# Ordering of the Pool engine's low-part subtractions in a pipelined group-norm attention kernel

A Trainium2 kernel in raw Bass, reviewed for correctness before it was run.

## The reference

~~~python
import numpy as np
import jax
import jax.numpy as jnp
def _softmax(x, axis=-1):
    return jax.nn.softmax(x, axis=axis)
def _gelu(x):
    return jax.nn.gelu(x, approximate=True)
def _silu(x):
    return jax.nn.silu(x)
def _sigmoid(x):
    return jax.nn.sigmoid(x)
def _layernorm(x, axis=-1, eps=1e-05):
    m = jnp.mean(x, axis=axis, keepdims=True)
    v = jnp.var(x, axis=axis, keepdims=True)
    return (x - m) / jnp.sqrt(v + eps)
def _scatter_add(tgt, idx, src, axis=0):
    return tgt.at[idx].add(src)
def _segment_sum(src, seg, n):
    return jax.ops.segment_sum(src, seg, n)
kernel_name = 'mk_conv_preact_d1_conv_nchw384_r2_6287c4'
def setup_inputs(seed: int=0):
    np.random.seed(seed)
    _w = jnp.asarray
    def _rec_inputs():
        import jax
        import jax.numpy as jnp
        _gk = jax.random.key(seed)
        x = -0.0001538 + 1 * jax.random.normal(jax.random.fold_in(_gk, 1), (16, 192, 32, 32), jnp.float32)
        return x
    x = _rec_inputs()
    def _L0_conv_setup():
        import jax, jax.numpy as jnp
        import numpy as np
        DIM = 192
        DIM_HEAD = 32
        NUM_HEAD = DIM // DIM_HEAD
        SCALE = DIM_HEAD ** (-0.5)
        key = jax.random.key(seed)
        k1, k2, k3, k4 = jax.random.split(key, 4)
        x = jax.random.normal(k1, (16, DIM, 32, 32), dtype=jnp.float32)
        qkv_w = jax.random.normal(k2, (3 * DIM, DIM), dtype=jnp.float32) * DIM ** (-0.5)
        proj_w = jax.random.normal(k3, (DIM, DIM), dtype=jnp.float32) * DIM ** (-0.5)
        proj_b = jax.random.normal(k4, (DIM,), dtype=jnp.float32) * 0.01
        return {'x': x, 'qkv_w': qkv_w, 'proj_w': proj_w, 'proj_b': proj_b}
    _L0_conv_all = _L0_conv_setup()
    _L0_conv_in = {k: v for k, v in _L0_conv_all.items() if k in ('qkv_w', 'proj_w', 'proj_b')}
    del _L0_conv_all
    return {'x': x, 'L0_conv_qkv_w': _L0_conv_in['qkv_w'], 'L0_conv_proj_w': _L0_conv_in['proj_w'], 'L0_conv_proj_b': _L0_conv_in['proj_b']}
def reference(x, L0_conv_qkv_w, L0_conv_proj_w, L0_conv_proj_b):
    import jax
    import jax.numpy as jnp
    def _L0_conv_ref(x, qkv_w, proj_w, proj_b):
        import jax, jax.numpy as jnp
        import numpy as np
        DIM = 192
        DIM_HEAD = 32
        NUM_HEAD = DIM // DIM_HEAD
        SCALE = DIM_HEAD ** (-0.5)
        B, C, H, W = x.shape
        N = H * W
        xt = x.reshape(B, C, N).transpose(0, 2, 1)
        qkv = jnp.einsum('bnc,oc->bno', xt, qkv_w)
        qkv = qkv.reshape(B, N, 3, NUM_HEAD, DIM_HEAD).transpose(2, 0, 3, 1, 4)
        q, k, v = (qkv[0], qkv[1], qkv[2])
        attn = jnp.einsum('bhnd,bhmd->bhnm', q, k) * SCALE
        attn = jax.nn.softmax(attn, axis=-1)
        out = jnp.einsum('bhnm,bhmd->bhnd', attn, v)
        out = out.transpose(0, 2, 1, 3).reshape(B, N, C)
        out = jnp.einsum('bnc,oc->bno', out, proj_w) + proj_b
        return out.transpose(0, 2, 1).reshape(B, C, H, W)
    def _gn(v, G=32, eps=1e-05):
        B_, C_, H_, W_ = v.shape
        g = v.reshape(B_, G, C_ // G, H_, W_)
        m = jnp.mean(g, axis=(2, 3, 4), keepdims=True)
        s = jnp.var(g, axis=(2, 3, 4), keepdims=True)
        return ((g - m) / jnp.sqrt(s + eps)).reshape(v.shape)
    def _ln_c(v, eps=1e-06):
        m = jnp.mean(v, axis=1, keepdims=True)
        s = jnp.var(v, axis=1, keepdims=True)
        return (v - m) / jnp.sqrt(s + eps)
    def _ln_t(v, eps=1e-05):
        m = jnp.mean(v, axis=-1, keepdims=True)
        s = jnp.var(v, axis=-1, keepdims=True)
        return (v - m) / jnp.sqrt(s + eps)
    def _to_tokens(v):
        B_, C_, H_, W_ = v.shape
        return v.reshape(B_, C_, H_ * W_).transpose(0, 2, 1)
    def _from_tokens(t, like):
        B_, C_, H_, W_ = like.shape
        return t.transpose(0, 2, 1).reshape(B_, C_, H_, W_)
    x = x + _L0_conv_ref(_gn(x), L0_conv_qkv_w, L0_conv_proj_w, L0_conv_proj_b)
    return x
_drawn_inputs = setup_inputs
def setup_inputs(seed=0):
    import zlib
    import numpy as np
    out = dict(_drawn_inputs(seed))
    spreads = {}
    factors = {'L0_conv_proj_b': 6.007}
    for name, (base, spread) in spreads.items():
        noise = np.random.default_rng([zlib.crc32(name.encode()), seed]).standard_normal(out[name].shape)
        drawn = base * np.exp(spread * noise) if base else spread * noise
        out[name] = jnp.asarray(drawn.astype(out[name].dtype))
    for name, factor in factors.items():
        out[name] = (out[name] * factor).astype(out[name].dtype)
    return out
~~~

## The kernel before

This version failed with a data race:

~~~text
RaceCondition: Serialization hazard (Pool instruction with Q7 core 4 reading SBUF partitions 64-79 then Pool instruction with Q7 core 0 reading SBUF partitions 64-79): the earlier instruction is Pool instruction #8 and engine Pool is only synchronized with Pool instructions through #7 when the current instruction issues; two Q7 cores both reading, or both writing, the same 16 SBUF partitions at the same time can corrupt data and hang the Pool engine (seen on trn2 hardware). Make the Pool engine wait for the earlier instruction's completion before it issues the current one.
Earlier instruction:
I-8169 :  PL TensorTensor wait:S[xhat_ready]>=4 out=[dt.float16@xhat_a_lo_set:[[2048, 128], [1, 1024]]] in=[dt.float32@xhat_set:[[2048, 128], [1, 1024]], dt.float16@xhat_a_hi_set:[[2048, 128], [1, 1024]]] op=AluOpType.subtract  update:S[xlo_ready]++1
Current instruction:
I-8170 :  PL TensorTensor out=[dt.float16@xhat_b_set+131072:[[2048, 64], [1, 1024]]] in=[dt.float32@xhat_set+132096:[[2048, 64], [1, 1024]], dt.float16@xhat_b_set+131072:[[2048, 64], [1, 1024]]] op=AluOpType.subtract  update:S[xlo_ready]++1
~~~

~~~python
from contextlib import ExitStack
from math import sqrt
import numpy as np
import concourse.bass as bass
from concourse import mybir
F32 = mybir.dt.float32
F16 = mybir.dt.float16
ALU = mybir.AluOpType
ACT = mybir.ActivationFunctionType
AX_X = mybir.AxisListType.X
BATCH = 16
C = 192
H = W = 32
N = H * W
HEADS = 6
D = C // HEADS
GROUPS = 32
GROUP = C // GROUPS
EPS = 1e-5
SCALE = D ** -0.5
P = 128
HALF = 512
HALVES = N // HALF
TILES = N // P
PAIRS = HEADS // 2
SLOTS = PAIRS * TILES
CB = C - P
SCORE_UNITS = 4
SCORE_BANKS = 3
RING = 4
OM = C // 2
STACK = 3 * D
SHIFTED = STACK + 2
SHIFT = 2.0 ** 15
LIMIT = 8192.0
XHAT_MAX = sqrt(GROUP * N)
SHIFT_SLOTS = {1: 2, 9: 0, 17: 1}
MEAN_SLOT, VAR_SLOT = 2, 3
XHAT_SLOTS = (4, 5, 6, 7)
PROJ_SLOTS = (5, 6, 7, 8)
V_SLOTS = (10, 11, 12, 13)
QK_SLOTS = (14, 15, 16, 18, 19, 20)
NORM_SLOTS = {3: 2, 11: 0, 19: 1}
LOAD_SLOT = 8
STATS = 9
XHAT = 4
MOVE = 16
STACK_MOVES = 12
class Step:
    def __init__(self, b, at, misc, odd):
        self.b = b
        self.parity = at % 2
        self.attend = 0 <= at < BATCH
        self.shift_last = self.attend
        self.maxima = 0 <= at + 1 < BATCH
        self.project_in = 0 <= at + 2 < BATCH
        self.tail = 0 <= at - 1 < BATCH
        self.misc = misc
        self.odd = odd
    def uses(self):
        out = []
        for s in range(SLOTS):
            if self.maxima:
                out += [(s, "max", u) for u in range(SCORE_UNITS)]
            if s in SHIFT_SLOTS and (self.shift_last if SHIFT_SLOTS[s] == PAIRS - 1 else self.maxima):
                out.append((s, "shift", SHIFT_SLOTS[s]))
            if self.project_in and s == MEAN_SLOT:
                out.append((s, "mean", 0))
            if self.project_in and s == VAR_SLOT:
                out.append((s, "var", 0))
            if self.tail and s in PROJ_SLOTS:
                out.append((s, "proj", PROJ_SLOTS.index(s)))
            if self.maxima and s in V_SLOTS:
                out.append((s, "v", V_SLOTS.index(s)))
            if self.project_in and s in QK_SLOTS:
                out.append((s, "qk", QK_SLOTS.index(s)))
        return out
    def at_slot(self, s):
        return [(self.misc + n, (self.odd + n) % 2, kind, i)
                for n, (slot, kind, i) in enumerate(self.uses()) if slot == s]
    def ordinal(self, kind, index):
        return self.misc + [(k, i) for _, k, i in self.uses()].index((kind, index))
LOOP_FIRST, LOOP_END = 1, 13
def run_steps(eng, step):
    misc = 0
    for at in range(-2, LOOP_FIRST):
        st = Step(at, at, misc, misc % 2)
        step(st)
        misc += len(st.uses())
    per = len(Step(LOOP_FIRST, LOOP_FIRST, 0, 0).uses())
    with eng.Fori(0, (LOOP_END - LOOP_FIRST) // 2) as i:
        for k in range(2):
            step(Step(2 * i + (LOOP_FIRST + k), LOOP_FIRST + k, 2 * per * i + (misc + per * k),
                      (misc + per * k) % 2))
    misc += per * (LOOP_END - LOOP_FIRST)
    for at in range(LOOP_END, BATCH + 1):
        st = Step(at, at, misc, misc % 2)
        step(st)
        misc += len(st.uses())
def due(count):
    return not isinstance(count, int) or count > 0
def group_norm_attention(nc, x, qkv_wT, proj_wT, proj_b, group_mean, identity, out):
    with ExitStack() as ctx:
        def sb(name, shape, dt):
            return ctx.enter_context(nc.sbuf_tensor(name, shape, dt))
        def psum(name, shape):
            return ctx.enter_context(nc.psum_tensor(name, shape, F32))
        def sem(name):
            return ctx.enter_context(nc.semaphore(name))
        scores_ps = psum("scores_ps", [P, SCORE_BANKS, HALF])
        misc_ps = psum("misc_ps", [P, 2, HALF])
        heads_ps = psum("heads_ps", [P, 2, HALF])
        sums_ps = psum("sums_ps", [P, HALF])
        q_stack = sb("q_stack", [P, 2, HEADS, N], F16)
        k_stack = sb("k_stack", [P, 2, HEADS, N], F16)
        v_sb = sb("v_sb", [P, 2, TILES, C], F32)
        probs = sb("probs", [P, 2, RING, N], F32)
        prob_pairs = sb("prob_pairs", [P, 2, 2, N], F32)
        xhat_a_hi = sb("xhat_a_hi", [P, 2, N], F16)
        xhat_a_lo = sb("xhat_a_lo", [P, 2, N], F16)
        xhat_b = sb("xhat_b", [P, 2, N], F16)
        xhat = sb("xhat", [P, 2, N], F32)
        x_sb = sb("x_sb", [P, 2, N], F32)
        qk_hi = sb("qk_hi", [P, 3, N], F16)
        qk_lo = sb("qk_lo", [P, 3, N], F16)
        heads_out = sb("heads_out", [P, HALF], F32)
        sums_inv = sb("sums_inv", [P, HALF], F32)
        attn = sb("attn", [P, 2, N], F32)
        x_res = sb("x_res", [OM, 2, N], F32)
        y = sb("y", [OM, 2, N], F32)
        w_f32 = sb("w_f32", [P, 2, 3 * C], F32)
        w_hi = sb("w_hi", [P, 2, 3 * C], F16)
        w_lo = sb("w_lo", [P, 2, 3 * C], F16)
        wp = sb("wp", [P, 2, C], F32)
        bias = sb("bias", [OM, 2], F32)
        mean_a = sb("mean_a", [P, 2, P], F32)
        mean_b = sb("mean_b", [CB, 2, P], F32)
        ident = sb("ident", [P, P], F32)
        ones = sb("ones", [P, P], F32)
        ones_v = sb("ones_v", [P, D], F32)
        l1_max = sb("l1_max", [P, 3], F32)
        unscale = sb("unscale", [P, 3], F32)
        rescale = sb("rescale", [P, 3], F32)
        exp_scale = sb("exp_scale", [P, 1], F32)
        half_stats = sb("half_stats", [P, 2, HALVES, 6], F32)
        chan_stats = sb("chan_stats", [P, 2, 2], F32)
        neg_mu = sb("neg_mu", [P, 2], F32)
        mu_off = sb("mu_off", [P, 2], F32)
        mu_off2 = sb("mu_off2", [P, 2], F32)
        chan_var = sb("chan_var", [P, 2], F32)
        var_eps = sb("var_eps", [P, 2], F32)
        minus_half = sb("minus_half", [P, 2], F32)
        rstd = sb("rstd", [P, 2], F32)
        neg_mu_rstd = sb("neg_mu_rstd", [P, 2], F32)
        half_max = sb("half_max", [P, 2, TILES, HALVES], F32)
        neg_max = sb("neg_max", [P, 2 * TILES], F32)
        shift_rows = sb("shift_rows", [2 * TILES, 2, P], F16)
        const_loaded = sem("const_loaded")
        setup = sem("setup")
        l1_ready = sem("l1_ready")
        x_loaded = sem("x_loaded")
        stats_step = sem("stats_step")
        halves_seen = sem("halves_seen")
        rstd_step = sem("rstd_step")
        xhat_ready = sem("xhat_ready")
        xlo_ready = sem("xlo_ready")
        misc_filled = sem("misc_filled")
        misc_freed = sem("misc_freed")
        qk_hi_ready = sem("qk_hi_ready")
        stacked = [sem(f"stacked{p}") for p in range(PAIRS)]
        neg_max_ready = sem("neg_max_ready")
        shift_step = sem("shift_step")
        shift_moved = sem("shift_moved")
        scores_ready = sem("scores_ready")
        probs_ready = sem("probs_ready")
        pairs_added = sem("pairs_added")
        heads_done = sem("heads_done")
        sums_done = sem("sums_done")
        inverted = sem("inverted")
        norm_done = sem("norm_done")
        attn_moved = sem("attn_moved")
        res_loaded = sem("res_loaded")
        y_stored = sem("y_stored")
        block = ctx.enter_context(nc.Block())
        @block.sync
        def _(sp):
            sp.dma_start(w_f32[:, 0, :], qkv_wT[0:P, :]).then_inc(const_loaded, MOVE)
            for r in range(2):
                sp.dma_start(w_f32[CB * r:CB * (r + 1), 1, :], qkv_wT[P:C, :]).then_inc(const_loaded, MOVE)
            sp.dma_start(wp[:, 0, :], proj_wT[0:P, :]).then_inc(const_loaded, MOVE)
            sp.dma_start(wp[0:CB, 1, :], proj_wT[P:C, :]).then_inc(const_loaded, MOVE)
            sp.dma_start(bias[:, :], proj_b).then_inc(const_loaded, MOVE)
            sp.dma_start(ident[:, :], identity).then_inc(const_loaded, MOVE)
            sp.dma_start(mean_a[:, 0, :], group_mean[0:P, 0:P]).then_inc(const_loaded, MOVE)
            sp.dma_start(mean_b[:, 0, :], group_mean[P:C, 0:P]).then_inc(const_loaded, MOVE)
            for r in range(2):
                to = slice(CB * r, CB * (r + 1))
                sp.dma_start(mean_a[:, 1, to], group_mean[0:P, P:C]).then_inc(const_loaded, MOVE)
                sp.dma_start(mean_b[:, 1, to], group_mean[P:C, P:C]).then_inc(const_loaded, MOVE)
            def load_x(j):
                sp.dma_start(x_sb[:, 0, :], x[j, 0:P, :]).then_inc(x_loaded, MOVE)
                for r in range(2):
                    sp.dma_start(x_sb[CB * r:CB * (r + 1), 1, :], x[j, P:C, :]).then_inc(x_loaded, MOVE)
            load_x(0)
            def stack_pair(par, p):
                for h in (2 * p, 2 * p + 1):
                    for stack, row, parts in ((q_stack, D * h, (qk_hi, qk_lo, qk_hi)),
                                              (k_stack, C + D * h, (qk_hi, qk_hi, qk_lo))):
                        for n, part in enumerate(parts):
                            sp.dma_start(stack[D * n:D * (n + 1), par, h, :],
                                         part[row % P:row % P + D, row // P, :]).then_inc(stacked[p], MOVE)
            def step(st):
                b = st.b
                for s in range(SLOTS):
                    if s == 0 and st.maxima and not (isinstance(b, int) and b < -1):
                        if st.tail:
                            sp.wait_ge(scores_ready, SCORE_UNITS * SLOTS * b)
                        stack_pair(1 - st.parity, PAIRS - 1)
                    if s in SHIFT_SLOTS:
                        p = SHIFT_SLOTS[s]
                        last = p == PAIRS - 1
                        if st.shift_last if last else st.maxima:
                            j, par = (b, st.parity) if last else (b + 1, 1 - st.parity)
                            sp.wait_ge(shift_step, 2 * (PAIRS * j + p + 1))
                            for part in range(2):
                                sp.dma_start(
                                    q_stack[STACK + part:STACK + part + 1, par, 2 * p:2 * p + 2, :],
                                    shift_rows[:, part, :]).then_inc(shift_moved, MOVE)
                    if s == 4 and st.tail:
                        sp.dma_start(x_res[:, :, :],
                                     x[b - 1, :, :].rearrange("(t p) n -> p t n", p=OM)).then_inc(res_loaded, MOVE)
                    if s in NORM_SLOTS:
                        p = NORM_SLOTS[s]
                        last = p == PAIRS - 1
                        if st.tail if last else st.attend:
                            j = b - 1 if last else b
                            sp.wait_ge(norm_done, PAIRS * j + p + 1)
                            if p == 0 and st.tail:
                                sp.wait_ge(misc_filled, st.ordinal("proj", 3) + 1)
                            row = 2 * D * p
                            for half in range(HALVES):
                                sp.dma_start(
                                    attn[row % P:row % P + 2 * D, row // P, HALF * half:HALF * (half + 1)],
                                    heads_out[2 * D * half:2 * D * (half + 1), :]).then_inc(attn_moved, MOVE)
                    if s == LOAD_SLOT and st.project_in and not (isinstance(b, int) and b + 3 >= BATCH):
                        sp.wait_ge(xhat_ready, XHAT * (b + 3))
                        load_x(b + 3)
                    if s == PROJ_SLOTS[-1] + 1 and st.tail:
                        sp.wait_ge(misc_freed, st.ordinal("proj", 3) + 1)
                        sp.dma_start(out[b - 1, :, :].rearrange("(t p) n -> p t n", p=OM),
                                     y[:, :, :]).then_inc(y_stored, MOVE)
                    if st.project_in and s in (QK_SLOTS[3] + 1, QK_SLOTS[5] + 1):
                        p = 0 if s == QK_SLOTS[3] + 1 else 1
                        sp.wait_ge(misc_freed, st.ordinal("qk", 3 if p == 0 else 5) + 1)
                        if st.attend:
                            sp.wait_ge(scores_ready, SCORE_UNITS * (SLOTS * b + TILES * (p + 1)))
                        stack_pair(st.parity, p)
            run_steps(sp, step)
            sp.wait_ge(y_stored, MOVE * BATCH)
        @block.tensor
        def _(pe):
            pe.wait_ge(const_loaded, MOVE * 13)
            pe.wait_ge(setup, 3)
            for i in range(3):
                sec = slice(C * i, C * (i + 1))
                pe.matmul(scores_ps[:, i, 0:C], ones[:, :], xhat[:, 0, sec], start=True, stop=False)
                last = pe.matmul(scores_ps[:, i, 0:C], ones[0:CB, :], xhat[0:CB, 1, sec], start=False, stop=True)
            last.then_inc(l1_ready, 1)
            def fill(st, use):
                g, bank, kind, i = use
                ps = misc_ps[:, bank, :]
                if due(g - 1):
                    pe.wait_ge(misc_freed, g - 1)
                if kind == "max":
                    s, (a, half) = i[0], divmod(i[1], 2)
                    p, tile = divmod(s, TILES)
                    par, h = 1 - st.parity, 2 * p + a
                    if tile == 0 and i[1] == 0:
                        pe.wait_ge(stacked[p], MOVE * STACK_MOVES * (st.b + 2))
                    last = pe.matmul(ps, q_stack[0:STACK, par, h, P * tile:P * (tile + 1)],
                                     k_stack[0:STACK, par, h, HALF * half:HALF * (half + 1)],
                                     start=True, stop=True)
                elif kind == "shift":
                    j = st.b if i == PAIRS - 1 else st.b + 1
                    pe.wait_ge(neg_max_ready, PAIRS * j + i + 1)
                    last = pe.transpose(misc_ps[0:2 * TILES, bank, 0:P], neg_max[:, :], ident[:, :])
                elif kind in ("mean", "var"):
                    pe.wait_ge(stats_step, STATS * (st.b + 2) + (6 if kind == "mean" else 9))
                    for t in range(2):
                        per_chan = (chan_stats[:, 0, 0:1], chan_stats[0:CB, 1, 0:1]) if kind == "mean" else \
                            (chan_var[:, 0:1], chan_var[0:CB, 1:2])
                        pe.matmul(misc_ps[:, bank, t:t + 1], mean_a[:, t, :], per_chan[0], start=True, stop=False)
                        last = pe.matmul(misc_ps[:, bank, t:t + 1], mean_b[:, t, :], per_chan[1],
                                         start=False, stop=True)
                elif kind == "qk":
                    t, half = divmod(i, 2)
                    if i == 0:
                        pe.wait_ge(xlo_ready, 2 * (st.b + 3))
                    o, n, par = slice(P * t, P * (t + 1)), slice(HALF * half, HALF * (half + 1)), st.parity
                    pe.matmul(ps, w_hi[:, 0, o], xhat_a_hi[:, par, n], start=True, stop=False)
                    pe.matmul(ps, w_lo[:, 0, o], xhat_a_hi[:, par, n], start=False, stop=False)
                    pe.matmul(ps, w_hi[:, 0, o], xhat_a_lo[:, par, n], start=False, stop=False)
                    pe.matmul(ps, w_hi[:, 1, o], xhat_b[:, par, n], start=False, stop=False)
                    last = pe.matmul(ps, w_lo[0:CB, 1, o], xhat_b[0:CB, par, n], start=False, stop=True)
                elif kind == "v":
                    par, o = 1 - st.parity, slice(2 * C, 3 * C)
                    for t in range(2):
                        n = slice(P * (2 * i + t), P * (2 * i + t + 1))
                        to = misc_ps[:, bank, C * t:C * (t + 1)]
                        pe.matmul(to, xhat_a_hi[:, par, n], w_hi[:, 0, o], start=True, stop=False)
                        pe.matmul(to, xhat_a_hi[:, par, n], w_lo[:, 0, o], start=False, stop=False)
                        pe.matmul(to, xhat_a_lo[:, par, n], w_hi[:, 0, o], start=False, stop=False)
                        pe.matmul(to, xhat_b[:, par, n], w_hi[:, 1, o], start=False, stop=False)
                        last = pe.matmul(to, xhat_b[0:CB, par, n], w_lo[0:CB, 1, o], start=False, stop=True)
                elif kind == "proj":
                    t, half = divmod(i, 2)
                    if i == 0:
                        pe.wait_ge(attn_moved, MOVE * HALVES * PAIRS * st.b)
                    o, n = slice(OM * t, OM * (t + 1)), slice(HALF * half, HALF * (half + 1))
                    pe.matmul(misc_ps[0:OM, bank, :], wp[:, 0, o], attn[:, 0, n], start=True, stop=False)
                    last = pe.matmul(misc_ps[0:OM, bank, :], wp[0:CB, 1, o], attn[0:CB, 1, n],
                                     start=False, stop=True)
                last.then_inc(misc_filled, 1)
            def score(st, s, u):
                p, tile = divmod(s, TILES)
                a, half = divmod(u, 2)
                h, g = 2 * p + a, SCORE_UNITS * (SLOTS * st.b + s) + u
                if tile == 0 and u == 0:
                    pe.wait_ge(shift_moved, MOVE * 2 * (PAIRS * st.b + p + 1))
                if due(g - SCORE_BANKS + 1):
                    pe.wait_ge(probs_ready, g - SCORE_BANKS + 1)
                pe.matmul(scores_ps[:, u_bank(s, u), :],
                          k_stack[0:SHIFTED, st.parity, h, P * tile:P * (tile + 1)],
                          q_stack[0:SHIFTED, st.parity, h, HALF * half:HALF * (half + 1)],
                          start=True, stop=True).then_inc(scores_ready, 1)
            def weigh(b, par, s):
                p, tile = divmod(s, TILES)
                pe.wait_ge(probs_ready, SCORE_UNITS * (SLOTS * b + s + 1))
                if tile == 0 and due(PAIRS * b + p - 1):
                    pe.wait_ge(norm_done, PAIRS * b + p - 1)
                for half in range(HALVES):
                    for a in range(2):
                        at, h = D * (2 * half + a), 2 * p + a
                        last = pe.matmul(heads_ps[at:at + D, (par + p) % 2, :],
                                         v_sb[:, par, tile, D * h:D * (h + 1)],
                                         probs[:, a, s % RING, HALF * half:HALF * (half + 1)],
                                         start=(tile == 0), stop=(tile == TILES - 1))
                last.then_inc(heads_done, 1)
            def count(b, j):
                p, jj = divmod(j, TILES // 2)
                pe.wait_ge(pairs_added, 2 * (SLOTS // 2 * b + j + 1))
                if jj == 0 and due(PAIRS * b + p):
                    pe.wait_ge(norm_done, PAIRS * b + p)
                for half in range(HALVES):
                    for a in range(2):
                        at = D * (2 * half + a)
                        last = pe.matmul(sums_ps[at:at + D, :], ones_v[:, :],
                                         prob_pairs[:, a, j % 2, HALF * half:HALF * (half + 1)],
                                         start=(jj == 0), stop=(jj == TILES // 2 - 1))
                last.then_inc(sums_done, 1)
            pe.wait_ge(setup, SETUP)
            def step(st):
                for s in range(SLOTS):
                    uses = [(g, bank, kind, (s, i) if kind == "max" else i) for g, bank, kind, i in st.at_slot(s)]
                    units = [u for u in uses if u[2] == "max"]
                    others = [u for u in uses if u[2] != "max"]
                    for u in range(SCORE_UNITS):
                        if st.attend:
                            score(st, s, u)
                        if units:
                            fill(st, units[u])
                        if u == 1:
                            if s == 0 and st.tail:
                                weigh(st.b - 1, 1 - st.parity, SLOTS - 1)
                            elif s > 0 and st.attend:
                                weigh(st.b, st.parity, s - 1)
                    if s in (0, 2) and st.tail:
                        count(st.b - 1, SLOTS // 2 - 2 + s // 2)
                    elif s >= 4 and s % 2 == 0 and st.attend:
                        count(st.b, s // 2 - 2)
                    for use in others:
                        fill(st, use)
            run_steps(pe, step)
        @block.scalar
        def _(act):
            def step(st):
                for s in range(SLOTS):
                    if st.attend:
                        for u in range(SCORE_UNITS):
                            a, half = divmod(u, 2)
                            g = SCORE_UNITS * (SLOTS * st.b + s) + u
                            if u == 0 and due(SLOTS * st.b + s - RING + 1):
                                act.wait_ge(heads_done, SLOTS * st.b + s - RING + 1)
                                act.wait_ge(pairs_added, 2 * (SLOTS // 2 * st.b + (s - RING) // 2 + 1))
                            act.wait_ge(scores_ready, g + 1)
                            nc.scalar.activation(probs[:, a, s % RING, HALF * half:HALF * (half + 1)],
                                                 scores_ps[:, u_bank(s, u), :], ACT.Exp,
                                                 scale=exp_scale[:, 0:1]).then_inc(probs_ready, 1)
                    if st.project_in and s in XHAT_SLOTS:
                        k = XHAT_SLOTS.index(s)
                        t, hi = divmod(k, 2)
                        if k == 0:
                            act.wait_ge(rstd_step, 2 * (st.b + 3))
                            if due(2 * (st.b + 2)):
                                act.wait_ge(xlo_ready, 2 * (st.b + 2))
                        to = (xhat[:, t, :], (xhat_a_hi, xhat_b)[t][:, st.parity, :])[hi]
                        nc.scalar.activation(to, x_sb[:, t, :], ACT.Identity, bias=neg_mu_rstd[:, t:t + 1],
                                             scale=rstd[:, t:t + 1]).then_inc(xhat_ready, 1)
                    for g, bank, kind, i in st.at_slot(s):
                        if kind == "qk":
                            t, half = divmod(i, 2)
                            if i == 0 and due(st.b + 2):
                                for p in range(PAIRS):
                                    act.wait_ge(stacked[p], MOVE * STACK_MOVES * (st.b + 2))
                            act.wait_ge(misc_filled, g + 1)
                            nc.scalar.copy(qk_hi[:, t, HALF * half:HALF * (half + 1)],
                                           misc_ps[:, bank, :]).then_inc(qk_hi_ready, 1)
            run_steps(act, step)
        @block.gpsimd
        def _(pool):
            def step(st):
                for s in range(SLOTS):
                    if st.project_in and s == VAR_SLOT:
                        pool.wait_ge(misc_freed, st.ordinal("var", 0) + 1)
                        nc.gpsimd.tensor_tensor(rstd[:, :], var_eps[:, :], minus_half[:, :],
                                                ALU.pow).then_inc(rstd_step, 1)
                        pool.wait_ge(rstd_step, 2 * (st.b + 2) + 1)
                        nc.gpsimd.tensor_tensor(neg_mu_rstd[:, :], neg_mu[:, :], rstd[:, :],
                                                ALU.mult).then_inc(rstd_step, 1)
                    if st.project_in and s == XHAT_SLOTS[-1]:
                        pool.wait_ge(xhat_ready, XHAT * (st.b + 3))
                        nc.gpsimd.tensor_tensor(xhat_a_lo[:, st.parity, :], xhat[:, 0, :],
                                                xhat_a_hi[:, st.parity, :], ALU.subtract).then_inc(xlo_ready, 1)
                        nc.gpsimd.tensor_tensor(xhat_b[CB:P, st.parity, :], xhat[CB:P, 1, :],
                                                xhat_b[CB:P, st.parity, :], ALU.subtract).then_inc(xlo_ready, 1)
                    if st.attend and s % 2 == 1:
                        j = s // 2
                        for a in range(2):
                            pool.wait_ge(probs_ready, SCORE_UNITS * (SLOTS * st.b + s) + 2 * (a + 1))
                            if a == 0 and due(SLOTS // 2 * st.b + j - 1):
                                pool.wait_ge(sums_done, SLOTS // 2 * st.b + j - 1)
                            nc.gpsimd.tensor_tensor(prob_pairs[:, a, j % 2, :], probs[:, a, (s - 1) % RING, :],
                                                    probs[:, a, s % RING, :], ALU.add).then_inc(pairs_added, 1)
            run_steps(pool, step)
        @block.vector
        def _(dve):
            nc.vector.memset(minus_half[:, :], -0.5)
            nc.vector.memset(k_stack[STACK:SHIFTED, :, :, :], SHIFT)
            nc.vector.memset(ones[:, :], 1.0).then_inc(setup, 1)
            dve.wait_ge(const_loaded, MOVE * 13)
            for t in range(2):
                nc.vector.scalar_tensor_tensor(out=xhat[:, t, 0:3 * C], in0=w_f32[:, t, :], scalar=-1.0,
                                               in1=w_f32[:, t, :], op0=ALU.mult,
                                               op1=ALU.max).then_inc(setup, 1)
            dve.wait_ge(l1_ready, 1)
            nc.vector.tensor_reduce(l1_max[:, :], scores_ps[:, :, 0:C], AX_X, ALU.max).then_inc(setup, 1)
            dve.wait_ge(setup, 4)
            nc.vector.tensor_scalar(unscale[:, :], l1_max[:, :], XHAT_MAX / LIMIT, 1e-30,
                                    ALU.mult, ALU.max).then_inc(setup, 1)
            dve.wait_ge(setup, 5)
            nc.vector.reciprocal(rescale[:, :], unscale[:, :]).then_inc(setup, 1)
            nc.vector.tensor_scalar(exp_scale[:, :], unscale[:, 0:1], unscale[:, 1:2], SCALE,
                                    ALU.mult, ALU.mult).then_inc(setup, 1)
            dve.wait_ge(setup, 7)
            nc.vector.tensor_scalar(ones_v[:, :], ones[:, 0:D], rescale[:, 2:3], None,
                                    ALU.mult).then_inc(setup, 1)
            for t in range(2):
                for i in range(3):
                    sec = slice(C * i, C * (i + 1))
                    nc.vector.tensor_scalar(w_f32[:, t, sec], w_f32[:, t, sec], rescale[:, i:i + 1], None,
                                            ALU.mult).then_inc(setup, 1)
            dve.wait_ge(setup, 14)
            nc.vector.tensor_copy(w_hi[:, :, :], w_f32[:, :, :]).then_inc(setup, 1)
            dve.wait_ge(setup, 15)
            nc.vector.tensor_tensor(w_lo[:, :, :], w_f32[:, :, :], w_hi[:, :, :], ALU.subtract).then_inc(setup, 1)
            def statistics(st):
                j = st.b + 2
                dve.wait_ge(x_loaded, MOVE * 3 * (j + 1))
                for t in range(2):
                    for half in range(HALVES):
                        nc.vector.bn_stats(half_stats[:, t, half, :],
                                           x_sb[:, t, HALF * half:HALF * (half + 1)]).then_inc(stats_step, 1)
                dve.wait_ge(stats_step, STATS * j + 4)
                dve.sem_inc(halves_seen, 1)
                for t in range(2):
                    nc.vector.bn_aggr(chan_stats[:, t, :],
                                      half_stats[:, t, :, :].rearrange("p a b -> p (a b)")).then_inc(stats_step, 1)
            def read(st, s, use):
                g, bank, kind, i = use
                dve.wait_ge(misc_filled, g + 1)
                if kind == "max":
                    a, half = divmod(i, 2)
                    tile = s % TILES
                    nc.vector.tensor_reduce(half_max[:, a, tile, half:half + 1], misc_ps[:, bank, :], AX_X,
                                            ALU.max).then_inc(misc_freed, 1)
                elif kind == "shift":
                    j = st.b if i == PAIRS - 1 else st.b + 1
                    k = PAIRS * j + i
                    if due(k):
                        dve.wait_ge(shift_moved, MOVE * 2 * k)
                    turned = misc_ps[0:2 * TILES, bank, 0:P]
                    nc.vector.tensor_scalar(shift_rows[:, 0, :], turned, 1.0 / SHIFT, None,
                                            ALU.mult).then_inc(shift_step, 1)
                    dve.wait_ge(shift_step, 2 * k + 1)
                    nc.vector.scalar_tensor_tensor(out=shift_rows[:, 1, :], in0=turned, scalar=1.0 / SHIFT,
                                                   in1=shift_rows[:, 0, :], op0=ALU.mult,
                                                   op1=ALU.subtract).then_inc(shift_step, 1)
                    dve.wait_ge(shift_step, 2 * k + 2)
                    dve.sem_inc(misc_freed, 1)
                elif kind == "mean":
                    j = st.b + 2
                    nc.vector.tensor_scalar(neg_mu[:, :], misc_ps[:, bank, 0:2], -1.0, None,
                                            ALU.mult).then_inc(misc_freed, 1)
                    dve.wait_ge(misc_freed, g + 1)
                    nc.vector.tensor_tensor(mu_off[:, :], chan_stats[:, :, 0], neg_mu[:, :],
                                            ALU.add).then_inc(stats_step, 1)
                    dve.wait_ge(stats_step, STATS * j + 7)
                    nc.vector.tensor_tensor(mu_off2[:, :], mu_off[:, :], mu_off[:, :],
                                            ALU.mult).then_inc(stats_step, 1)
                    dve.wait_ge(stats_step, STATS * j + 8)
                    nc.vector.tensor_tensor(chan_var[:, :], chan_stats[:, :, 1], mu_off2[:, :],
                                            ALU.add).then_inc(stats_step, 1)
                elif kind == "var":
                    nc.vector.tensor_scalar(var_eps[:, :], misc_ps[:, bank, 0:2], EPS, None,
                                            ALU.add).then_inc(misc_freed, 1)
                elif kind == "qk":
                    t, half = divmod(i, 2)
                    n = slice(HALF * half, HALF * (half + 1))
                    dve.wait_ge(qk_hi_ready, 6 * (st.b + 2) + i + 1)
                    nc.vector.tensor_tensor(qk_lo[:, t, n], misc_ps[:, bank, :], qk_hi[:, t, n],
                                            ALU.subtract).then_inc(misc_freed, 1)
                elif kind == "v":
                    nc.vector.tensor_copy(v_sb[:, 1 - st.parity, 2 * i:2 * i + 2, :].rearrange("p t c -> p (t c)"),
                                          misc_ps[:, bank, 0:2 * C]).then_inc(misc_freed, 1)
                elif kind == "proj":
                    t, half = divmod(i, 2)
                    n = slice(HALF * half, HALF * (half + 1))
                    if i == 0:
                        dve.wait_ge(res_loaded, MOVE * st.b)
                        if due(st.b - 1):
                            dve.wait_ge(y_stored, MOVE * (st.b - 1))
                    nc.vector.scalar_tensor_tensor(out=y[:, t, n], in0=misc_ps[0:OM, bank, :],
                                                   scalar=bias[:, t:t + 1], in1=x_res[:, t, n], op0=ALU.add,
                                                   op1=ALU.add).then_inc(misc_freed, 1)
            def normalise(b, par, p):
                k = PAIRS * b + p
                dve.wait_ge(sums_done, TILES // 2 * (k + 1))
                nc.vector.reciprocal(sums_inv[:, :], sums_ps[:, :]).then_inc(inverted, 1)
                dve.wait_ge(inverted, k + 1)
                if due(k):
                    dve.wait_ge(attn_moved, MOVE * HALVES * k)
                nc.vector.tensor_tensor(heads_out[:, :], heads_ps[:, (par + p) % 2, :], sums_inv[:, :],
                                        ALU.mult).then_inc(norm_done, 1)
            def step(st):
                for s in range(SLOTS):
                    if s == 0 and st.project_in:
                        statistics(st)
                    if s in NORM_SLOTS:
                        p = NORM_SLOTS[s]
                        if p == PAIRS - 1:
                            if st.tail:
                                normalise(st.b - 1, 1 - st.parity, p)
                        elif st.attend:
                            normalise(st.b, st.parity, p)
                    uses = st.at_slot(s)
                    for use in uses:
                        read(st, s, use)
                    if s % TILES == TILES - 1 and st.maxima:
                        last = [g for g, _, kind, _ in uses if kind == "max"][-1]
                        dve.wait_ge(misc_freed, last + 1)
                        nc.vector.tensor_reduce(neg_max[:, :],
                                                half_max[:, :, :, :].rearrange("p a t h -> p (a t) h"),
                                                AX_X, ALU.max, negate=True).then_inc(neg_max_ready, 1)
            run_steps(dve, step)
SETUP = 16
def u_bank(s, u):
    return (SCORE_UNITS * s + u) % SCORE_BANKS
def kernel(x, L0_conv_qkv_w, L0_conv_proj_w, L0_conv_proj_b):
    import concourse.bacc as bacc
    from concourse.bass_utils import run_bass_kernel_spmd
    channel = np.arange(C) // GROUP
    arrays = {
        "x": np.ascontiguousarray(x).reshape(BATCH, C, N),
        "qkv_wT": np.ascontiguousarray(np.asarray(L0_conv_qkv_w).T),
        "proj_wT": np.ascontiguousarray(np.asarray(L0_conv_proj_w).T),
        "proj_b": np.ascontiguousarray(np.asarray(L0_conv_proj_b).reshape(2, OM).T),
        "group_mean": np.where(channel[:, None] == channel[None, :], np.float32(1.0 / GROUP), np.float32(0.0)),
        "identity": np.eye(P, dtype=np.float32),
    }
    nc = bacc.Bacc("TRN2", target_bir_lowering=False, num_devices=1)
    ins = [nc.dram_tensor(name, a.shape, mybir.dt.from_np(a.dtype), kind="ExternalInput").ap()
           for name, a in arrays.items()]
    out = nc.dram_tensor("out", (BATCH, C, N), F32, kind="ExternalOutput").ap()
    group_norm_attention(nc, *ins, out)
    r = run_bass_kernel_spmd(nc, [arrays], core_ids=[0])
    return r.results[0]["out"].reshape(BATCH, C, H, W)
~~~

## The change

The kernel fuses group norm, six-head attention, projection and residual over 16 images, pipelined across five engines with hand-placed semaphores. The Pool engine computes the fp16 low parts of the normalised input: once over 128 partitions for channels 0–127, and once over partitions 64–127, where the duplicate of channels 128–191 lies. The change makes Pool wait for the first subtraction before it issues the second, and for the second before it continues. No two Q7 cores can then be on the same 16 partitions through different instructions.

~~~diff
--- before.py
+++ after.py
@@ -430,10 +430,12 @@
                     if st.project_in and s == XHAT_SLOTS[-1]:
                         pool.wait_ge(xhat_ready, XHAT * (st.b + 3))
                         nc.gpsimd.tensor_tensor(xhat_a_lo[:, st.parity, :], xhat[:, 0, :],
                                                 xhat_a_hi[:, st.parity, :], ALU.subtract).then_inc(xlo_ready, 1)
+                        pool.wait_ge(xlo_ready, 2 * (st.b + 2) + 1)
                         nc.gpsimd.tensor_tensor(xhat_b[CB:P, st.parity, :], xhat[CB:P, 1, :],
                                                 xhat_b[CB:P, st.parity, :], ALU.subtract).then_inc(xlo_ready, 1)
+                        pool.wait_ge(xlo_ready, 2 * (st.b + 3))
                     if st.attend and s % 2 == 1:
                         j = s // 2
                         for a in range(2):
                             pool.wait_ge(probs_ready, SCORE_UNITS * (SLOTS * st.b + s) + 2 * (a + 1))
~~~

## The check

The check is the build for the chip, then a run in the instruction-level simulator with its race detector on. The run must end, and the outputs must be finite and agree with the reference within bounds. The ways it can end:

A. it passes
B. a data race: two accesses to the same memory (SBUF, PSUM or DRAM) that nothing orders, a PSUM bank conflict among them
C. a semaphore race: a wait that different increments can meet, or an increment or clear that is not ordered with a wait and can change what the wait sees
D. deadlock or hang: instructions wait on each other for ever, whether the build finds the cycle, the simulator stops, or the run times out
E. NaN or inf turns up in an output or on the way
F. wrong values: finite, but they differ from the reference by more than the check allows
G. a read of memory that was never written or still holds another tile's data, or an access out of bounds
H. the build refuses the kernel: no space, an operand or instruction that the hardware rules do not allow, or a check of the builder such as low-precision accumulation
I. the chip stops the program with an error

## The review, before the run

**Pool serialisation, the reported fault.** The subtraction on `xhat_b[CB:P, ...]` starts at partition 64, so by the tool message Q7 core 0 serves partitions 64–79. In every 128-partition instruction, core 4 serves them. Both edges around this instruction must be closed.
- Before it: `pool.wait_ge(xlo_ready, 2 * (st.b + 2) + 1)`. Each project-in step adds 2, so 2(b+2) stand before the step and the first subtraction makes 2(b+2)+1. At b=-2 the wait is for 1.
- After it: `pool.wait_ge(xlo_ready, 2 * (st.b + 3))`, which is 2 at b=-2. It stands before the `prob_pairs` adds of slot 7 and the next step's `pow`.
- All other Pool instructions cover partitions 0–127, so each core keeps its own partitions.

**`xlo_ready` counts.** Only Pool increments it, and the two increments are now strictly ordered. PE waits for 2(b+3) at `qk` and ACT for 2(b+2) before it rewrites `xhat`; both agree. Pool waits only on work it has already issued, so no cycle appears. The loop expressions have the same form as the existing `rstd_step` wait.

**Code after the old stop.** The earlier run ended in the first step, so the rest needs its own check.
- `misc_ps`: each use adds one to `misc_filled` and one to `misc_freed`. A full step has 96+3+2+4+4+6 = 115 uses. The bank alternates, and `g - 1` frees use g-2. The loop advances 230 per trip, so bank parity holds.
- `scores_ps`: 96 units per image divide by 3 banks; `g - SCORE_BANKS + 1` frees unit g-3.
- `heads_ps`: bank (b+p)%2 equals (3b+p)%2, and `norm_done` ≥ 3b+p-1 frees the pair two back. `sums_ps` waits for 3b+p.
- `probs` ring: slot s waits for the weighing of slot s-4 and for pair (s-4)//2. At s=0 this is pair 10 of the previous image, which holds slot 20.
- `prob_pairs`: pair j waits until pair j-2 is counted, which PE does at slot 2j.
- `q_stack`/`k_stack`: 2·2·3 = 12 moves per pair. Pair 2 waits for `scores_ready` 96b; pairs 0 and 1 wait for 4(24b+8) and 4(24b+16). ACT waits for all `stacked` counts before overwriting `qk_hi`.
- `shift_rows`: DVE waits for `shift_moved` 32k before rewriting, so these moves are serial.
- `attn`: pair 0 waits for the last projection fill; PE waits for `attn_moved` 96b.
- `x_sb`, `x_res`, `y`: serial through `xhat_ready`, `misc_freed` and `y_stored`. The last load is image 15 at step 12.
- Constants: 13 moves; `setup` reaches 16.

**Deadlock.** SP runs in order, so slots 0, 1, 3, 8, 9, 11, 17, 19 and 21 were followed. Each waits on work of its own or an earlier slot, and none of that needs a later SP move. At slots 3 and 7, Pool waits for work that needs no pair newer than those already added. The drain steps 14–16 use the same `uses()` list on all engines.

**Initialisation and layout.** `x_sb`, `w_f32` and `mean_a`/`mean_b` fill both halves of the second tile. `wp` and `attn` are read only on `0:CB` there. The stack rows 96–97 come from the memset and the shift moves. PSUM is exactly eight banks; SBUF is near 196 KB per partition, below the usable limit.

**Numerics.** `xhat_b` against the duplicated `w_hi` gives w_hi·(hi+lo), and `w_lo[0:CB]` adds the third term. Scaled values stay under 8192 in fp16. An error in the per-query shift cancels in the normalisation, and `ones_v` removes the v scaling.

**Least trusted place.** `half_max` is read by the `neg_max` reduce at slots 7, 15 and 23. DVE writes it again at the next slot with no wait on `neg_max_ready`. This is a write after a read on one in-order engine, where the earlier reads go first. Read-after-write pairs on DVE do carry waits.

Chances: A 82%, B 8%, C 2%, D 2%, E 1%, F 3%, G 1%, H 1%, I 0%.

Forecast: A

## The result

The version failed with a data race.

~~~text
RaceCondition: Single-core race (core 0)
WRITE(half_max) without proper synchronization with prior op READ(half_max) which is DVE instruction #79, but this WRITE is only synchronized with DVE instructions through #78.
Prior Instruction I-9007 : DVE TensorReduce wait:S[misc_freed]>=42 out=[dt.float32@neg_max_set:[[16, 128], [1, 16]]] in=[dt.float32@half_max_set:[[32, 128], [2, 16], [1, 2]]] op=AluOpType.max axis=AxisListType.X negate=True  update:S[neg_max_ready]++1
Current Instruction I-9009 : DVE TensorReduce wait:S[misc_filled]>=43 out=[dt.float32@half_max_set:[[32, 128], [1, 1]]] in=[dt.float32@misc_ps_set:[[1024, 128], [1, 512]]] op=AluOpType.max axis=AxisListType.X  update:S[misc_freed]++1
~~~

## The repair

A later version passed the same check. Against the failing version:

~~~diff
--- before.py
+++ after.py
@@ -493,6 +493,8 @@
                 if kind == "max":
                     a, half = divmod(i, 2)
                     tile = s % TILES
+                    if tile == 0 and i == 0 and due(PAIRS * (st.b + 1) + s // TILES):
+                        dve.wait_ge(neg_max_ready, PAIRS * (st.b + 1) + s // TILES)
                     nc.vector.tensor_reduce(half_max[:, a, tile, half:half + 1], misc_ps[:, bank, :], AX_X,
                                             ALU.max).then_inc(misc_freed, 1)
                 elif kind == "shift":
@@ -547,6 +549,8 @@
             def normalise(b, par, p):
                 k = PAIRS * b + p
                 dve.wait_ge(sums_done, TILES // 2 * (k + 1))
+                if due(k):
+                    dve.wait_ge(norm_done, k)
                 nc.vector.reciprocal(sums_inv[:, :], sums_ps[:, :]).then_inc(inverted, 1)
                 dve.wait_ge(inverted, k + 1)
                 if due(k):
~~~

## Which parts matter

Each of these was run through the same check:

- only the part of the repair at lines 496 to 496 (from `nc.vector.tensor_reduce(half_max[:, a, tile, half:half + 1], misc_ps[:`) of the failing version: passed the check
- only the part of the repair at lines 550 to 550 (from `nc.vector.reciprocal(sums_inv[:, :], sums_ps[:, :]).then_inc(inverted,`) of the failing version: failed with a data race, as before

## Why

**The fault.** `half_max` has one copy, and both its writer and its reader are DVE instructions. The `max` branch of `read` fills it with `nc.vector.tensor_reduce(half_max[:, a, tile, half:half + 1], ...).then_inc(misc_freed, 1)`. At the end of each head pair, `nc.vector.tensor_reduce(neg_max[:, :], half_max[...])` reads all of it and signals `neg_max_ready`. DVE never waits on `neg_max_ready`. At the next slot it writes `half_max` again from tile 0, and at the reported place nothing orders that write after the completion of the read.

**The numbers.** The step at -2 has 8 misc uses: mean, var and six `qk`, numbered 0 to 7.

The step at -1 starts at 8 and has four `max` uses in each slot, plus mean in slot 2 and var in slot 3. Slots 0 to 7 therefore take 32 + 2 = 34 uses, numbered 8 to 41. The last is a `max`, so the line `dve.wait_ge(misc_freed, last + 1)` waits for 42, which is the `misc_freed]>=42` on the prior instruction.

Slot 8 begins with use 42, whose `dve.wait_ge(misc_filled, g + 1)` waits for 43, as printed on the current instruction. Its output is one column at the base of `half_max`: `a` = 0, tile 0, half 0.

The message says the write is synchronised through #78 and the read is #79. The wait for 42 covers the fills before the reduce, but not the reduce itself.

**Why no other engine closes it.** `misc_filled` at 43 comes from PE, whose fill of use 42 waits for `misc_freed` at 41 and, at tile 0, for `stacked[1]`. Neither depends on this `neg_max_ready`. PE's own wait on it stands in the `shift` use, at slots 9 and 17 and at slot 1 of the next step. That is one slot after each first rewrite, so by the code the boundaries at slots 8 and 16 have the same gap. At slot 0 of a step with `project_in`, `statistics` first waits on `stats_step` for four `bn_stats` that DVE issues after the reduce, so at slot 0 the same gap stands only in step 14, where `statistics` does not run.

**The repair.** The effective lines are in the `max` branch:
- `if tile == 0 and i == 0 and due(PAIRS * (st.b + 1) + s // TILES):`
- `dve.wait_ge(neg_max_ready, PAIRS * (st.b + 1) + s // TILES)`

At b = -1 the threshold is 0 at slot 0 (skipped), 1 at slot 8 and 2 at slot 16. At b = 0, slot 0, it is 3. That is the number of `neg_max` reduces issued so far. Later fills of the pair follow this wait on DVE. This part alone passed the check. It cures the gap, because the write now waits for the reader's completion.

The `norm_done` wait in `normalise` plays no part in the failure: alone it failed with a data race, as before, and the other part passes without it. It guards `sums_inv`, which the previous multiply reads and the reciprocal rewrites. That pair was already ordered through PE. `count` waits for `norm_done` at `PAIRS * b + p` = k before the sums of pair k start, and `normalise` waits for `sums_done` at 4(k + 1).

**The Pool waits.** The waits added by the change under review were not reported, and the change touched neither of the two `half_max` instructions. They remain in the version that passed.

**Not settled.** The runs do not show whether the unordered write could ever change a value. The report concerns ordering, and no comparison of outputs is shown for this version.

## On a chip

Harm on a chip is not established. The Trainium skill ("VectorE: DVE Perf Modes") measures stale data for a same-engine read-after-write without a semaphore, but gives no measurement for this write-after-read, and its PSUM page calls the VectorE queue strict FIFO. By the code the rewritten column is at the start of what the earlier reduce reads, and the new value comes only from a 512-element reduction, so damage looks unlikely; that is reasoning from the code, not run.

## The review in hindsight

The review forecast A and gave B 8%. It found the right buffer under "Least trusted place", including that DVE rewrites `half_max` "with no wait on `neg_max_ready`". The step that went wrong is the closing one: "This is a write after a read on one in-order engine, where the earlier reads go first." It took issue order on one engine to satisfy the race detector without checking that.

Two things spoke against it before this run. The earlier error text, although its rule is about Q7 cores, says that Pool "is only synchronized with Pool instructions through #7". This suggests a detector that tracks one engine's own completed instructions and does not take program order as enough.

The code shows the pattern too. `sums_inv` is reused under a chain through PE, and `shift_rows` under `dve.wait_ge(shift_step, 2 * k + 2)`. Following `neg_max_ready` in the same way finds its only waiter in PE's `shift` use, one slot after the rewrite.

The Pool counts in the review were right, and its waits were not reported again.

## What to carry to other kernels

In hand-synchronised code under this detector, treat a write after a read by two compute instructions on the same engine as needing a completion wait or an explicit drain, just like a read after a write. For each single-copy buffer, find a semaphore that its last reader or, for a compute reader, a later compute instruction on its engine increments and check that the next writer waits on it, directly or through a chain of other engines' waits, or, on the same engine, that an explicit drain stands between. When a change fixes one same-engine race that stopped the run early, search the code after that point for the same kind of reuse.
